# A change to a kernel

A Trainium2 kernel in raw Bass. Each change is traced through the code before it is run; then its result is given, and at the end why.

## The inputs

The reference program's inputs, by name, type and shape:

~~~text
L0_attn_x: float32 [8, 512, 128]
L0_attn_ln_g: float32 [128]
L0_attn_ln_b: float32 [128]
L0_attn_w_xproj: float32 [128, 192]
L0_attn_w_dt: float32 [64, 128]
L0_attn_b_dt: float32 [128]
L0_attn_A_log: float32 [128, 64]
L0_attn_D_ssm: float32 [128]
L0_attn_w_ssm_out: float32 [128, 128]
L0_attn_wq: float32 [128, 128]
L0_attn_wk: float32 [128, 32]
L0_attn_wv: float32 [128, 32]
L0_attn_wo: float32 [128, 128]
L0_attn_rel_bias: float32 [65, 16]
L0_attn_w_wm: float32 [128, 128]
L0_attn_b_wm: float32 [128]
L0_attn_episodic: float32 [1, 512, 16]
L0_attn_w_dc1: float32 [16, 64]
L0_attn_b_dc1: float32 [64]
L0_attn_w_dc2: float32 [64, 128]
L0_attn_b_dc2: float32 [128]
L0_attn_w_imp: float32 [128, 1]
L0_attn_b_imp: float32 [1]
L0_attn_w_conv: float32 [128, 4]
L0_attn_b_conv: float32 [128]
L0_ffn_kernel: float32 [128, 128]
L0_ffn_bias: float32 [128]
L0_ffn_a: float32 [128, 16]
L0_ffn_b: float32 [16, 128]
~~~

## The kernel

This version passes the check below. Parts that the changes do not touch are left out, as marked.

~~~python
from contextlib import ExitStack
import concourse.bass as bass
from concourse import mybir
F32 = mybir.dt.float32
BF16 = mybir.dt.bfloat16
ALU = mybir.AluOpType
ACT = mybir.ActivationFunctionType
AX = mybir.AxisListType
NB = 8
L = 512
D = 128
NT = L // 128
H, KVH, HD = 16, 4, 8
REP = H // KVH
W = 32
NBLK = L // W
HALO = W
LP = L + 2 * HALO
NS = 64
DTR = 64
# ... lines 21 to 24 left out
EPS = 1e-5
MASKED = -1.0e9
BIG = 3.0e38
UNITS = D // 2
GROUPS = UNITS // 4
RW_ATTN, RW_SSM, RW_CONV, RW_MEM, MEM_MIX = 0.2, 0.45, 0.15, 0.2, 0.3
ROUND = 12582912.0
RELPAD = 160
PRE = {n: i for i, n in enumerate(["xaT", "xnT", "dti", "dtpre", "B", "C", "q", "k", "v"])}
MEM = {n: i for i, n in enumerate(["es0", "conv", "es1", "pt0", "es2", "pt1", "es3", "pt2", "pt3"])}
TAIL = {n: i for i, n in enumerate(["proj", "back", "zT", "ffn"])}
N_PRE, N_MEM, N_TAIL = len(PRE), len(MEM), len(TAIL)
JOB_AT = {12: ("t", "back"), 14: ("p", "xaT"), 16: ("p", "xnT"), 18: ("t", "zT"), 20: ("t", "ffn"),
          22: ("p", "dti"), 24: ("p", "dtpre"), 26: ("p", "B"), 28: ("p", "C"), 30: ("m", "es0"),
          36: ("m", "conv"), 38: ("m", "es1"), 41: ("m", "pt0"), 43: ("m", "es2"), 46: ("m", "pt1"),
# ... lines 40 to 45 stand in the diff
      "ln_stats": 3, "ln_aggr": 4, "ln_root": 4, "ln_apply": 11, "scale_xn": 13,
      "softplus_logs": 25, "rounding": 26, "log1p": 26, "dt": 28, "u": 29, "high": 34,
      "r0": 33, "r1": 34, "mid": 39, "lo0": 39, "lo1": 40, "tanh": 37, "gate": 40}
# ... lines 49 to 58 left out
LN = {n: i + 1 for i, n in enumerate(
    ["stats", "aggr", "ve", "r", "vr", "vrr", "ve2", "r2", "xa", "xn"])}
N_LN = len(LN)
SP = {n: i + 1 for i, n in enumerate(
    ["abs", "relu", "exp", "ln", "sum", "lost", "log1p", "dt", "u", "hi0", "hi1", "r0", "r1", "mid0",
     "mid1", "lo0", "lo1"])}
N_SP = len(SP)
# ... lines 66 to 70 left out
N_PROJ = 3 + 4 + REP
N_Q_DMA = KVH * REP
N_V_DMA = 12
def hybrid_block_kernel(nc, x, ln_g, ln_b, w_xproj, w_dt, b_dt, A_log, D_ssm, w_ssm_out, wq, wk, wv,
# ... lines 75 to 77 left out
    with ctx:
        def sb(name, shape, dt=F32):
            return ctx.enter_context(nc.sbuf_tensor(name, shape, dt))
        def sem(name):
            return ctx.enter_context(nc.semaphore(name))
        bank = [ctx.enter_context(nc.psum_tensor(f"bank{i}", [128, 512], F32)) for i in range(8)]
        dtP, uP, yP, sP, ptP, jobP = bank[0:2], bank[2:4], bank[4], bank[5], bank[6], bank[7]
        ident = sb("ident", [128, 128])
        sel_bc = sb("sel_bc", [96, GROUPS, 2, NS], BF16)
        sel_red = sb("sel_red", [128, GROUPS, 32])
        mhalf = sb("mhalf", [128, NT])
        eps_t = sb("eps_t", [128, NT])
        w_dti = sb("w_dti", [D, DTR])
        w_B2 = sb("w_B2", [D, 2, NS])
        w_C2 = sb("w_C2", [D, 2, NS])
        w_dt_s = sb("w_dt_s", [DTR, D])
        wq_s = sb("wq_s", [D, H * HD])
        wv_raw = sb("wv_raw", [D, KVH, HD])
        wk_raw = sb("wk_raw", [D, KVH, HD])
        wk_p = sb("wk_p", [D, KVH, 32])
        wv_p = sb("wv_p", [D, KVH, 32])
        wo_p = sb("wo_p", [128, REP, D])
# ... lines 100 to 105 left out
        g_col, b_col, bdt_col, bconv_col, bwm_col, bdc2_col, dssm_col = (cols[:, i:i + 1] for i in range(7))
# ... lines 107 to 123 left out
        ones_row = sb("ones_row", [1, 128])
# ... lines 125 to 137 left out
        xa = sb("xa", [128, NT, D])
        xn = sb("xn", [128, NT, D])
        xaT = [sb(f"xaT{p}", [D, LP]) for p in range(2)]
        xnT = sb("xnT", [D, L])
        B2 = [sb(f"B2_{p}", [128, L]) for p in range(2)]
        C2 = [sb(f"C2_{p}", [128, L]) for p in range(2)]
        sp_e, sp_r = (t[:, :, :].rearrange("p t d -> p (t d)") for t in (xn, xa))
        sp_l = sb("sp_l", [D, L])
        sp_t = sb("sp_t", [D, L])
        uv = sb("uv", [D, L])
        dti, dtv, res = sp_l[0:DTR, :], sp_t, (sp_e, sp_r)
        parts = [sb(f"parts{i}", [D, 3, L], BF16) for i in range(2)]
        spread = [[sb(f"spread{i}_{p}", [96, 4, L], BF16) for p in range(2)] for i in range(2)]
        qn = sb("qn", [H * HD, L])
        v_tok = sb("v_tok", [128, NT, KVH * 32])
        q4 = sb("q4", [128, NBLK, REP, W])
        k4 = sb("k4", [128, KVH, LP])
        vw = sb("vw", [3 * W, NBLK, KVH, 32])
        dA = sb("dA", [128, 4, L])
        dbx = sb("dbx", [128, 2, L])
        hst = sb("hst", [128, 4, L])
        prod = sb("prod", [128, 8, L])
        yT = sb("yT", [D, L])
# ... lines 161 to 166 left out
        ao4 = sb("ao4", [128, REP, L])
# ... lines 168 to 171 left out
        mprobT = sb("mprobT", [128, 4, L])
        epiT, hidT, decT = mprobT[0:CD, 0, :], mprobT[0:64, 1, :], mprobT[:, 2, :]
        cv_v = sb("cv_v", [D, L])
        cv_a = sb("cv_a", [D, L])
        cs = sb("cs", [D, L])
        fT = sb("fT", [D, L])
# ... lines 178 to 186 left out
        w_first, w_in = sem("w_first"), sem("w_in")
# ... lines 188 to 191 left out
        pool_zeros = sem("pool_zeros")
        w_padded = sem("w_padded")
        w_scaled = sem("w_scaled")
        const_ready = sem("const_ready")
# ... lines 196 to 203 left out
        done = {f: sem(f"{f}_job_done") for f in "pmt"}
        ln_step, sp_step, cv_step, l2_step = sem("ln_step"), sem("sp_step"), sem("cv_step"), sem("l2_step")
        parts_in, q_in, v_in = sem("parts_in"), sem("q_in"), sem("v_in")
# ... lines 207 to 209 left out
        INDEX = {"p": PRE, "m": MEM, "t": TAIL}
        def wait(eng, s, value):
            if isinstance(value, int) and value <= 0:
                return
# ... lines 214 to 219 stand in the diff
            front(0, 0)
            body(0, 0)
            with eng.Fori(0, (NB - 2) // 2) as k:
# ... lines 223 to 228 left out
        def last(B):
            return isinstance(B, int) and B == NB - 1
        INIT = {n: i + 1 for i, n in enumerate(
            ["A_t", "A_e", "A_n", "rel_t", "rel_c",
             "epi_t", "epi_c", "hid", "gelu", "dec", "dec_c", "dec_s", "dec_t", "dec_m",
# ... lines 234 to 239 stand in the diff
            def column(v):
                return v.rearrange("(p a) -> p a", a=1)
            def x_load(b):
                sp.dma_start(x_sb[:, b, :, :], x[b].rearrange("(t p) d -> p t d", p=128)) \
# ... lines 244 to 246 left out
            for dst, src in ((g_col, column(ln_g)), (b_col, column(ln_b)), (w_dti[:, :], w_xproj[:, 0:DTR]),
                             (w_dt_s[:, :], w_dt), (bdt_col, column(b_dt)),
                             (w_B2[:, 0, :], w_xproj[:, DTR:DTR + NS]), (w_B2[:, 1, :], w_xproj[:, DTR:DTR + NS]),
                             (w_C2[:, 0, :], w_xproj[:, DTR + NS:]), (w_C2[:, 1, :], w_xproj[:, DTR + NS:]),
                             (wq_s[:, :], wq), (wk_raw[:, :, :].rearrange("d a b -> d (a b)"), wk),
                             (wv_raw[:, :, :].rearrange("d a b -> d (a b)"), wv)):
                sp.dma_start(dst, src).then_inc(w_first, 16)
                n += 1
                if n == 2:
                    for j in range(2):
                        sp.dma_start(alog2[:, j, :], A_log).then_inc(a_in, 16)
            assert n == N_FIRST_DMA
            sp.dma_start(rel_raw[:, :], rel_bias).then_inc(a_in, 16)
            x_load(1)
            n = 0
            for dst, src in ((bconv_col, column(b_conv)), (bwm_col, column(b_wm)), (bdc2_col, column(b_dc2)),
                             (dssm_col, column(D_ssm)), (wconv_s[:, :], w_conv),
                             (epi[:, :, :], episodic[0].rearrange("(c p) k -> p c k", p=128)),
                             (w_dc1_s[:, :], w_dc1), (bdc1_col[:, :], column(b_dc1)), (w_dc2_s[:, :], w_dc2),
                             (wf[:, :], ffn_w), (fa[:, :], ffn_a), (fb[:, :], ffn_b),
                             (bias_row[:, :], ffn_bias.rearrange("(a n) -> a n", a=1)),
# ... lines 268 to 274 stand in the diff
                    .then_inc(w_in, 16)
                n += 1
            assert n == N_W_DMA
            sp.wait_ge(init, INIT["rel_c"])
            sp.dma_start(rel_dram, relpad[:, :].unsqueeze(1).to_broadcast([H, W, RELPAD])).then_inc(rel_out, 16)
            sp.wait_ge(rel_out, 16)
            flat = rel_dram.rearrange("h q k -> (h q k)")
            for v in range(3):
                for r in range(REP):
                    src = bass.AP(flat.tensor, flat.offset + r * W * RELPAD + W,
                                  [[RELPAD - 1, W], [REP * W * RELPAD, KVH], [1, 3 * W]])
                    sp.dma_start(bias3[r * W:(r + 1) * W, v, :, :], src).then_inc(bias_in, 16)
            def body(B, p):
# ... lines 288 to 292 left out
                if not last(B):
                    front(B + 1, 1 - p)
            def front(B, p):
                wait(sp, u_ready, (B - 1) * UNITS)
                wait(sp, dt_ready, (B - 1) * UNITS)
                for part, made in enumerate(("hi", "mid", "lo")):
                    for i in range(2):
                        wait(sp, sp_step, B * N_SP + SP[f"{made}{i}"])
                        for c in range(4):
                            sp.dma_start(spread[i][p][32 * part:32 * part + 32, c, :],
                                         parts[i][32 * c:32 * c + 32, part, :]).then_inc(parts_in, 16)
                wait(sp, done["p"], job_count("p", B, "q"))
                for g in range(KVH):
                    for r in range(REP):
                        h = g * REP + r
                        sp.dma_start(q4[32 * g:32 * g + HD, :, r, :],
                                     qn[h * HD:(h + 1) * HD, :].rearrange("p (n q) -> p n q", q=W)).then_inc(q_in, 16)
                wait(sp, done["p"], job_count("p", B, "v"))
                for j in range(3):
                    for m in range(4):
                        blocks = [n for n in range(NBLK) if 0 <= n - 1 + j < NBLK and (n - 1 + j) % 4 == m]
                        t0 = (blocks[0] - 1 + j) // 4
                        sp.dma_start(vw[32 * j:32 * j + 32, blocks[0]:blocks[-1] + 1:4, :, :]
                                     .rearrange("p n g h -> p n (g h)"),
                                     v_tok[32 * m:32 * m + 32, t0:t0 + len(blocks), :]).then_inc(v_in, 16)
            def store(B, p):
                wait(sp, out_ready, B + 1)
                dst = out[B] if isinstance(B, int) else out[bass.ds(B, 1)].rearrange("a l d -> (a l) d")
                sp.dma_start(dst.rearrange("(t p) d -> p t d", p=128), outb[:, :, :]).then_inc(out_done, 16)
            run_batches(sp, front, body, store)
            sp.wait_ge(out_done, 16 * NB)
        @block.scalar
        def _(act):
# ... lines 326 to 328 left out
                                           jobP[64 * j:64 * j + 64, 0:D].rearrange("p (g j) -> p g j", j=2)[:, :, j],
                                           ACT.Exp)
            ins.then_inc(init, 1)
# ... lines 332 to 338 stand in the diff
                if s == 0:
                    act.wait_ge(w_in, 16 * N_W_DMA)
                    act.wait_ge(init, INIT["epi_t"])
                    nc.scalar.activation(epiT, jobP[0:CD, :], ACT.Copy).then_inc(init, 1)
                if s == 2:
                    act.wait_ge(init, INIT["hid"])
                    nc.scalar.activation(hidT, jobP[0:64, :], ACT.Gelu, bias=bdc1_col[:, :]).then_inc(init, 1)
                if s == 4:
                    act.wait_ge(init, INIT["dec"])
                    nc.scalar.activation(decT, jobP[:, :], ACT.Identity, bias=bdc2_col).then_inc(init, 1)
                    act.wait_ge(init, INIT["dec_c"])
                    nc.scalar.activation(decTs[:, :], decT, ACT.Copy, scale=float(D) ** -0.5).then_inc(init, 1)
                if s == 6:
                    act.wait_ge(init, INIT["dec_t"])
                    nc.scalar.activation(dec_m[:, :, :].rearrange("p c d -> p (c d)"), jobP[:, :], ACT.Copy,
                                         scale=RW_MEM * MEM_MIX).then_inc(init, 1)
                    nc.scalar.activation(wf_abs[:, :], wf[:, :], ACT.Abs).then_inc(init, 1)
                if s == 10:
                    act.wait_ge(init, INIT["w_bc"])
                    nc.scalar.activation(wsc[:, 0:1], jobP[:, 0:1], ACT.Copy).then_inc(init, 1)
                if s == 12:
                    act.wait_ge(init, INIT["fa_t"])
                    nc.scalar.activation(faT[:, :], jobP[0:RANK, 0:D], ACT.Copy).then_inc(init, 1)
            def scale_xn(B):
                wait(act, ln_step, B * N_LN + LN["xa"])
# ... lines 364 to 395 stand in the diff
                act.wait_ge(sp_step, B * N_SP + SP["exp"])
                nc.scalar.activation(sp_l[:, :], sp_e[:, :], ACT.Ln, bias=1.0).then_inc(sp_step, 1)
                nc.scalar.activation(sp_t[:, :], sp_e[:, :], ACT.Copy, bias=1.0).then_inc(sp_step, 1)
            def high_parts(B):
                wait(act, parts_in, B * 16 * N_PARTS_DMA)
                wait(act, sp_step, B * N_SP + SP["u"])
                for i, v in enumerate((dtv, uv)):
                    nc.scalar.activation(parts[i][:, 0, :], v[:, :], ACT.Copy).then_inc(sp_step, 1)
            def mid_parts(B):
                wait(act, sp_step, B * N_SP + SP["r1"])
                for i in range(2):
                    nc.scalar.activation(parts[i][:, 1, :], res[i][:, :], ACT.Copy).then_inc(sp_step, 1)
            def front(B, p):
                scale_xn(B)
                for name in PRE:
                    if name == "B":
                        softplus_logs(B)
                    if name == "q":
# ... lines 414 to 420 stand in the diff
                i, q = divmod(s, 4)
                wait(act, dt_ready, B * UNITS + s + 1)
                wait(act, scan_done, B * UNITS + s - 3)
                g = GROUPS * q + i
                nc.scalar.activation(dA[:, s % 4, :], dtP[s % 2][:, :], ACT.Exp, scale=A_rep[:, g:g + 1]) \
                    .then_inc(exp_done, 1)
            def y_copy(B):
                wait(act, red_done, (B + 1) * GROUPS)
                wait(act, ready["t"], B * N_TAIL)
                nc.scalar.activation(yT[:, :], yP[:, :], ACT.Copy).then_inc(y_evac, 1)
            def probabilities(B, k, half):
# ... lines 432 to 434 left out
                for g in (2 * half, 2 * half + 1):
                    ins = nc.scalar.activation(prob[:, k % 4, g, :], s_sb[:, k % 2, g, :], ACT.Exp,
                                               bias=nmax[:, k % 2, g:g + 1], scale=-1.0, accum_out=psum_r[:, k % 4, g:g + 1])
                if half == 1:
                    ins.then_inc(p_exp, 1)
            def probT_copy(B, k):
                wait(act, pt_ready, B * NBLK + k + 1)
                wait(act, pv_ready, B * NBLK + k)
                nc.scalar.activation(probT[:, :, :].rearrange("p g t -> p (g t)"), ptP[0:3 * W, :], ACT.Copy) \
                    .then_inc(pt_evac, 1)
            def ao_copy(B, k):
# ... lines 446 to 448 left out
                nc.scalar.activation(ao4[:, :, k * W:(k + 1) * W],
                                     ptP[:, 0:128].rearrange("p (r q) -> p r q", r=REP), ACT.Copy).then_inc(ao_evac, 1)
            def mem_exp(B, t):
# ... lines 452 to 454 left out
                ins = nc.scalar.activation(mprob[:, t % 2, :], jobP[:, :], ACT.Exp, bias=mmx[:, t:t + 1],
# ... lines 456 to 458 left out
                act.sem_inc(done["m"], 1)
            def memT_copy(B, t):
# ... lines 461 to 463 left out
                nc.scalar.activation(mprobT[:, :, t * 128:(t + 1) * 128],
                                     jobP[:, :].rearrange("p (c t) -> p c t", c=4), ACT.Copy).then_inc(done["m"], 1)
            def conv_bias(B):
                wait_job(act, "m", B, "conv")
                nc.scalar.activation(cv_v[:, :], jobP[:, :], ACT.Identity, bias=bconv_col).then_inc(cv_step, 1)
                act.wait_ge(cv_step, B * N_CV + CV["v"])
                act.sem_inc(done["m"], 1)
            def conv_tanh(B):
                nc.scalar.activation(cv_a[:, :], cv_v[:, :], ACT.Tanh, scale=0.5).then_inc(cv_step, 1)
            def proj_copy(B):
                wait_job(act, "t", B, "proj")
                nc.scalar.activation(fT[:, :], jobP[:, :], ACT.Identity, bias=bwm_s[:, :]).then_inc(done["t"], 1)
            def zT_copy(B):
                wait_job(act, "t", B, "zT")
                nc.scalar.activation(zT[:, :], jobP[:, :], ACT.Copy).then_inc(done["t"], 1)
            def empty_job(fam, name, B, p):
                if fam == "p":
                    if not last(B):
                        pre_job(name, B + 1, 1 - p)
                elif name == "zT":
                    if not first(B):
                        zT_copy(B - 1)
                elif name == "conv":
                    conv_bias(B)
                elif name[:2] == "pt":
                    memT_copy(B, int(name[2]))
            def body(B, p):
                for s in range(UNITS):
                    if s + AHEAD < UNITS:
                        unit_exp(B, s + AHEAD)
                    elif not last(B):
# ... lines 495 to 519 left out
                    if not last(B):
# ... lines 521 to 530 left out
                proj_copy(B)
                zT_copy(B)
            run_batches(act, front, body, tail)
# ... lines 534 to 552 stand in the diff
                    wait(pe, done["p"], job_count("p", 0, "v"))
                    transposes([epi[:, c, :] for c in range(4)], CD, 128).then_inc(init, 1)
                if s == 2:
                    pe.wait_ge(init, INIT["epi_c"])
                    mm(jobP[0:64, :], w_dc1_s[:, :], epiT, start=True, stop=True).then_inc(init, 1)
                if s == 4:
                    pe.wait_ge(init, INIT["gelu"])
                    mm(jobP[:, :], w_dc2_s[:, :], hidT, start=True, stop=True).then_inc(init, 1)
# ... lines 561 to 563 left out
                if s == 8:
                    pe.wait_ge(init, INIT["w_max"])
                    nc.tensor.transpose(jobP[0:1, 0:D], wmax[:, :], ident[:, :]).then_inc(init, 1)
                if s == 10:
                    pe.wait_ge(init, INIT["w_max1"])
                    mm(jobP[:, 0:1], ones_row[:, :], wmax1[:, :], start=True, stop=True).then_inc(init, 1)
                if s == 12:
                    pe.wait_ge(init, INIT["w_q3"])
                    nc.tensor.transpose(jobP[0:RANK, 0:D], fa[:, :], ident[:, :]).then_inc(init, 1)
                if s == 13:
                    pe.wait_ge(init, INIT["fa_c"])
                    mm(jobP[:, 0:D], faT[:, :], fb[:, :], start=True, stop=True).then_inc(init, 1)
# ... lines 576 to 579 left out
            def fill(fam, B, name):
                if before[0] is not None:
                    f, b, n = before[0]
                    wait(pe, done[f], job_count(f, b, n))
# ... lines 584 to 615 stand in the diff
                wait(pe, dbx_done, B * UNITS + s - 1)
                mm(uP[s % 2][:, :], sel_bc[:, i, :, :].rearrange("k j n -> k (j n)"), spread[1][p][:, q, :],
                   start=True, stop=True).then_inc(u_ready, 1)
            def unit_dt(B, p, s):
                i, q = divmod(s, 4)
                if s == 0:
                    wait(pe, parts_in, (B + 1) * 16 * N_PARTS_DMA)
                wait(pe, exp_done, B * UNITS + s - 1)
                mm(dtP[s % 2][:, :], sel_bc[:, i, :, :].rearrange("k j n -> k (j n)"), spread[0][p][:, q, :],
# ... lines 625 to 631 stand in the diff
            def y_start(B, p):
                if first(B):
                    pe.wait_ge(w_scaled, 1)
                wait(pe, y_evac, B)
                mm(yP[:, :], ddiag[:, :], xaT[p][:, HALO:HALO + L], start=True, stop=False,
                   skip_group_check=True).then_inc(y_started, 1)
            def reduce_group(B, i):
                wait(pe, prod_done, B * UNITS + 4 * i + 4)
                for q in range(4):
                    ins = mm(yP[32 * q:32 * q + 32, :], sel_red[:, i, :], prod[:, (i % 2) * 4 + q, :], start=False,
                             stop=(i == GROUPS - 1), skip_group_check=True)
                ins.then_inc(red_done, 1)
            def scores(B, p, k):
                if k == 0:
                    wait(pe, done["p"], job_count("p", B, "k"))
                    wait(pe, q_in, (B + 1) * 16 * N_Q_DMA)
                wait(pe, s_max, B * NBLK + k)
                mm(sP[:, 0:KVH * 3 * W], q4[:, k, :, :].rearrange("p r q -> p (r q)"), k4[:, :, k * W:k * W + 3 * W],
                   start=True, stop=True).then_inc(s_ready, 1)
            def prob_transposes(B, k):
                wait(pe, p_norm, B * NBLK + k + 1)
                wait(pe, ao_evac, B * NBLK + k)
                for g in range(KVH):
                    ins = nc.tensor.transpose(ptP[0:3 * W, g * 128:(g + 1) * 128], prob[:, k % 4, g, :], ident[:, :])
                ins.then_inc(pt_ready, 1)
            def values(B, p, k):
# ... lines 658 to 660 left out
                for g in range(KVH):
                    ins = mm(ptP[32 * g:32 * g + 32, 0:128], vw[:, k, g, :], probT[:, g, :], start=True, stop=True)
                ins.then_inc(pv_ready, 1)
            def conv_tap(B, p, tap):
                if tap == 0:
                    fill("m", B, "conv")
                o = HALO - (TAPS - 1) + tap
                ins = mm(jobP[:, :], convdiag[:, tap, :], xaT[p][:, o:o + L], start=(tap == 0), stop=(tap == TAPS - 1))
                if tap == TAPS - 1:
                    filled(ins, "m", B, "conv")
            def mem_job(name, B, p):
                fill("m", B, name)
                if name[:2] == "es":
                    t = int(name[2])
                    ins = mm(jobP[:, :], xaT[p][:, HALO + t * 128:HALO + (t + 1) * 128], decTs[:, :], start=True,
# ... lines 676 to 681 left out
            def project(B, p, n):
                if n == 0:
                    fill("t", B, "proj")
                    ins = mm(jobP[:, :], w_x[:, :], xaT[p][:, HALO:HALO + L], start=True, stop=False)
                elif n == 1:
                    wait(pe, cv_step, (B + 1) * N_CV)
                    ins = mm(jobP[:, :], cs_id[:, :], cs[:, :], start=False, stop=False)
                elif n < 6:
                    wait(pe, done["m"], job_count("m", B, "pt3"))
                    ins = mm(jobP[:, :], dec_m[:, n - 2, :], mprobT[:, n - 2, :], start=False, stop=False)
                elif n < 10:
                    wait(pe, ao_evac, (B + 1) * NBLK)
                    ins = mm(jobP[:, :], wo_p[:, n - 6, :], ao4[:, n - 6, :], start=False, stop=False)
                else:
                    wait(pe, y_evac, B + 1)
                    ins = mm(jobP[:, :], w_ssm[:, :], yT[:, :], start=False, stop=True)
                    filled(ins, "t", B, "proj")
            def tail_job(name, B, p):
                fill("t", B, name)
                if name == "back":
                    wait(pe, done["t"], job_count("t", B, "proj"))
                    ins = transposes([fT[:, t * 128:(t + 1) * 128] for t in range(NT)], 128, 128)
                elif name == "zT":
                    wait(pe, l2_step, B * N_L2 + L2["z"])
                    ins = transposes([z[:, t, :] for t in range(NT)], 128, 128)
                else:
                    wait(pe, done["t"], job_count("t", B, "zT"))
                    for t in range(NT):
                        mm(jobP[:, t * D:(t + 1) * D], zT[:, t * 128:(t + 1) * 128], W2[:, :], start=True,
                           stop=False)
                        ins = mm(jobP[:, t * D:(t + 1) * D], ones_row[:, :], bias_row[:, :], start=False, stop=True)
                filled(ins, "t", B, name)
            def body(B, p):
                before[0] = ("p", B, "v")
                for s in range(UNITS):
                    if s < UNITS - 1:
                        unit_u(B, p, s + 1)
                    elif not last(B):
# ... lines 720 to 722 left out
                    elif not last(B):
# ... lines 724 to 726 left out
                    else:
                        if s == AT["reduce"]:
                            reduce_group(B - 1, GROUPS - 1)
                        if 0 <= s - AT["project"] < N_PROJ:
                            project(B - 1, 1 - p, s - AT["project"])
# ... lines 732 to 744 left out
                    tap = s - JOB_SLOT["conv"] + TAPS - 1
# ... lines 746 to 748 left out
                    if fam == "t" and not first(B):
                        tail_job(name, B - 1, 1 - p)
                    if fam == "p" and not last(B):
# ... lines 752 to 759 stand in the diff
                for name in ("back", "zT", "ffn"):
                    tail_job(name, B, p)
            run_batches(pe, front, body, tail)
# ... lines 763 to 772 stand in the diff
                    v.memset(bias3[:, 0, :, 0:W], -MASKED)
                    v.memset(bias3[:, 2, :, 2 * W:3 * W], -MASKED).then_inc(bias_done, 1)
                    dve.wait_ge(bias_done, 1)
                if s == 2:
                    dve.wait_ge(w_in, 16 * N_W_DMA)
                    v.tensor_scalar(wo_p[:, :, :], wo_p[:, :, :], RW_ATTN, None, ALU.mult)
                    v.tensor_scalar(w_ssm[:, :], w_ssm[:, :], RW_SSM, None, ALU.mult)
                    v.scalar_tensor_tensor(w_x[:, :], w_x[:, :], RW_MEM, ident[:, :], ALU.mult, ALU.add)
                    v.tensor_scalar(cs_id[:, :], ident[:, :], 0.5 * RW_CONV, None, ALU.mult)
                    v.tensor_scalar(bwm_s[:, :], bwm_col, RW_MEM, None, ALU.mult)
                    v.tensor_scalar(ddiag[:, :], ident[:, :], dssm_col, None, ALU.mult).then_inc(w_scaled, 1)
                    for k in range(TAPS):
                        ins = v.tensor_scalar(convdiag[:, k, :], ident[:, :], wconv_s[:, k:k + 1], None, ALU.mult)
# ... lines 786 to 792 left out
                if s == 10:
# ... lines 794 to 796 left out
                    v.tensor_scalar(wsc[:, 1:2], wsc[:, 3:4], 7.0, None, ALU.mult)
                    v.tensor_scalar(wsc[:, 2:3], wsc[:, 0:1], 1.0 / 7.0, None, ALU.mult).then_inc(init, 1)
                    dve.wait_ge(init, INIT["w_s"])
                    v.tensor_scalar(wf_abs[:, :], wf[:, :], wsc[:, 1:2], ROUND, ALU.mult, ALU.add).then_inc(init, 1)
                    dve.wait_ge(init, INIT["w_q1"])
                    v.tensor_scalar(wf_abs[:, :], wf_abs[:, :], ROUND, 7.0, ALU.subtract, ALU.min).then_inc(init, 1)
                    dve.wait_ge(init, INIT["w_q2"])
                    v.tensor_scalar(wf_abs[:, :], wf_abs[:, :], -8.0, wsc[:, 2:3], ALU.max, ALU.mult).then_inc(init, 1)
                if s == 13:
                    dve.wait_ge(init, INIT["ab"])
                    v.tensor_tensor(W2[:, :], wf_abs[:, :], jobP[:, 0:D], ALU.add).then_inc(init, 1)
# ... lines 808 to 816 left out
            def ln_aggr(B):
# ... lines 818 to 821 left out
                v.tensor_scalar(ve[:, :], mv[:, :, 1], EPS, None, ALU.add).then_inc(ln_step, 1)
# ... lines 823 to 826 left out
            def ln_apply(B):
                dve.wait_ge(ln_step, B * N_LN + LN["r2"])
                for t in range(NT):
                    ins = v.tensor_scalar(xa[:, t, :], xin(B)[:, t, :], mv[:, t, 0:1], rr[:, t:t + 1], ALU.subtract,
                                          ALU.mult)
                ins.then_inc(ln_step, 1)
            def softplus_rounding(B):
                dve.wait_ge(sp_step, B * N_SP + SP["sum"])
                v.scalar_tensor_tensor(sp_t[:, :], sp_t[:, :], 1.0, sp_e[:, :], ALU.subtract, ALU.subtract) \
                    .then_inc(sp_step, 1)
            def front(B, p):
                ln_stats(B)
# ... lines 839 to 845 stand in the diff
                wait(dve, u_ready, B * UNITS + s + 1)
                wait(dve, scan_done, B * UNITS + s - 1)
                v.tensor_tensor(dbx[:, s % 2, :], uP[s % 2][:, :], B2[p][:, :], ALU.mult).then_inc(dbx_done, 1)
            def unit_scan(B, s):
# ... lines 850 to 852 left out
                v.tensor_tensor_scan(hst[:, s % 4, :], dA[:, s % 4, :], dbx[:, s % 2, :], 0.0, ALU.mult,
                                     ALU.add).then_inc(scan_done, 1)
# ... lines 855 to 857 left out
            def bias_and_max(B, k):
                row = 0 if k == 0 else 2 if k == NBLK - 1 else 1
                for g in range(KVH):
                    ins = v.tensor_tensor_reduce(s_sb[:, k % 2, g, :], sP[:, g * 3 * W:(g + 1) * 3 * W],
                                                 bias3[:, row, g, :], 1.0, BIG, ALU.add, ALU.min,
# ... lines 863 to 871 left out
            def mem_norm(B, t):
# ... lines 873 to 875 left out
                v.tensor_scalar(mprob[:, t % 2, :], mprob[:, t % 2, :], minv[:, t:t + 1], None, ALU.mult) \
                    .then_inc(m_norm, 1)
            def conv_gate(B):
                wait(dve, cv_step, B * N_CV + CV["tanh"])
                wait(dve, ready["t"], B * N_TAIL - N_TAIL + 1)
                v.scalar_tensor_tensor(cs[:, :], cv_a[:, :], 1.0, cv_v[:, :], ALU.add, ALU.mult).then_inc(cv_step, 1)
            def residual(B):
                wait_job(dve, "t", B, "back")
                v.tensor_tensor(x1[:, :, :], jobP[:, :].rearrange("p (t d) -> p t d", t=NT), xin(B), ALU.add) \
                    .then_inc(l2_step, 1)
                dve.wait_ge(l2_step, B * N_L2 + L2["x1"])
                dve.sem_inc(done["t"], 1)
# ... lines 888 to 892 left out
            def aggr2(B):
# ... lines 894 to 897 left out
                v.tensor_scalar(vz[:, :], mv2[:, :, 1], EPS, None, ALU.add).then_inc(l2_step, 1)
# ... lines 899 to 904 left out
            def output(B):
# ... lines 906 to 910 left out
                dve.sem_inc(done["t"], 1)
            def body(B, p):
                for s in range(UNITS):
                    if s == AT["ln_aggr"] and not last(B):
# ... lines 915 to 948 left out
                    if not last(B):
# ... lines 950 to 963 left out
                output(B)
            run_batches(dve, front, body, tail)
# ... lines 966 to 1036 stand in the diff
                    wait(pool, red_done, B * GROUPS + s // 4 - 1)
                g.tensor_tensor(prod[:, s % 8, :], hst[:, s % 4, :], C2[p][:, :], ALU.mult).then_inc(prod_done, 1)
            def prob_norm(B, k):
                wait(pool, p_inv, B * NBLK + k + 1)
                g.tensor_tensor(prob[:, k % 4, :, :], prob[:, k % 4, :, :],
                                pinv[:, k % 4, :].unsqueeze(2).to_broadcast([128, KVH, 3 * W]), ALU.mult) \
                    .then_inc(p_norm, 1)
            def root2(B):
                wait(pool, l2_step, B * N_L2 + L2["ve"])
                g.tensor_tensor(rz[:, :], vz[:, :], mhalf[:, :], ALU.pow).then_inc(l2_step, 1)
            def body(B, p):
                for s in range(UNITS):
# ... lines 1049 to 1054 left out
                            root2(B - 1)
                    if not last(B):
                        if 0 <= s - AT["ln_root"] < 5:
# ... lines 1058 to 1067 stand in the diff
_INS = ["L0_attn_x", "L0_attn_ln_g", "L0_attn_ln_b", "L0_attn_w_xproj", "L0_attn_w_dt", "L0_attn_b_dt",
        "L0_attn_A_log", "L0_attn_D_ssm", "L0_attn_w_ssm_out", "L0_attn_wq", "L0_attn_wk", "L0_attn_wv",
        "L0_attn_wo", "L0_attn_rel_bias", "L0_attn_w_wm", "L0_attn_b_wm", "L0_attn_episodic", "L0_attn_w_dc1",
        "L0_attn_b_dc1", "L0_attn_w_dc2", "L0_attn_b_dc2", "L0_attn_w_conv", "L0_attn_b_conv", "L0_ffn_kernel",
        "L0_ffn_bias", "L0_ffn_a", "L0_ffn_b"]
def kernel(**inputs):
# ... lines 1074 to 1084 left out
    out = nc.dram_tensor("out_0_dram", (NB, L, D), F32, kind="ExternalOutput").ap()
# ... lines 1086 to 1088 left out
~~~

## The check

Each version is built for the chip and then run in the instruction-level simulator with its race detector on. The run must end, and the outputs must be finite and agree with the reference within bounds. A version can fail by a data race, a semaphore race, a deadlock, NaN or inf, wrong values, a read of memory that it has not written, or a refusal by the build. The simulator fills memory that was never written with NaN and refuses most reads of bytes that still belong to an earlier tile. The race detector takes semaphore waits and drains, with what follows from them, as order. Queue order serves between TensorE's matmuls and transposes, except in the row-tile case below; on another engine it does not order a compute instruction's write after an earlier compute instruction's read, whatever the distance. It also counts as data races, when nothing orders them, two engines on one PSUM bank and 32-partition quadrant, reads included; two matmuls from different row tiles of one tiling mode into one bank and quadrant; and two Pool instructions in which different Q7 cores both read or both write the same 16 partitions, the cores being counted from each operand's start partition. A wait on an engine's compute instruction covers its earlier compute instructions. Most reads of SBUF or PSUM bytes last written under another tensor's name are refused, padding included.

## Change 1, to the kernel above

~~~diff
--- before.py
+++ after.py
@@ -40,6 +40,7 @@
           48: ("m", "es3"), 51: ("m", "pt2"), 53: ("p", "q"), 55: ("m", "pt3"), 57: ("p", "k"),
           62: ("p", "v")}
 EMPTY_LAG = 0
+N_EARLY = 6
 JOB_SLOT = {name: s for s, (_, name) in JOB_AT.items()}
 AT = {"project": 0, "reduce": 3, "y_start": 6, "y_copy": 5, "proj_copy": 10, "residual": 13, "aggr2": 14,
       "root2": 13, "normalise2": 16, "output": 20,
@@ -214,6 +215,8 @@
             eng.wait_ge(s, value)
         def job_count(fam, B, name):
             return B * COUNT[fam] + INDEX[fam][name] + 1
+        def job_bank(front, name):
+            return bank[4 + PRE[name] % 4] if front else jobP
         def wait_job(eng, fam, B, name):
             wait(eng, ready[fam], job_count(fam, B, name))
         def run_batches(eng, front, body, tail):
@@ -234,6 +237,23 @@
              "w_abs", "w_max", "w_maxt", "w_max1", "w_bc", "w_c", "w_r", "w_s", "w_q1", "w_q2", "w_q3",
              "fa_t", "fa_c", "ab", "W2"])}
         N_FIRST_DMA, N_W_DMA = 12, 19
+        def softplus_step(eng, B, name):
+            steps = {"log1p": (sp_l, sp_l, sp_t, ALU.subtract),
+                     "dt": (dtv, sp_l, sp_r, ALU.add),
+                     "u": (uv, dtv, xnT, ALU.mult)}
+            o, a, b, op = steps[name]
+            wait(eng, sp_step, B * N_SP + SP[name] - 1)
+            eng.tensor_tensor(o[:, :], a[:, :], b[:, :], op).then_inc(sp_step, 1)
+        def part_step(eng, B, name):
+            i = int(name[-1])
+            v = (dtv, uv)[i]
+            if name[0] == "r":
+                wait(eng, sp_step, B * N_SP + SP["hi1"] + i)
+                eng.tensor_tensor(res[i][:, :], v[:, :], parts[i][:, 0, :], ALU.subtract).then_inc(sp_step, 1)
+            else:
+                wait(eng, sp_step, B * N_SP + SP["mid1"] + i)
+                eng.tensor_tensor(parts[i][:, 2, :], res[i][:, :], parts[i][:, 1, :], ALU.subtract) \
+                    .then_inc(sp_step, 1)
         block = ctx.enter_context(nc.Block())
         @block.sync
         def _(sp):
@@ -268,7 +288,7 @@
                              (w_ssm[:, :], w_ssm_out), (w_x[:, :], w_wm)):
                 sp.dma_start(dst, src).then_inc(w_in, 16)
                 n += 1
-            sp.wait_ge(const_ready, 1)
+            sp.wait_ge(const_ready, 2)
             for g in range(KVH):
                 sp.dma_start(wo_p[32 * g:32 * g + HD, :, :],
                              wo[g * REP * HD:(g + 1) * REP * HD, :].rearrange("(r h) e -> h r e", r=REP)) \
@@ -332,7 +352,7 @@
             act.wait_ge(init, INIT["A_e"])
             nc.scalar.activation(A_rep[:, :], A_rep[:, :], ACT.Copy, scale=-1.0).then_inc(init, 1)
             act.wait_ge(init, INIT["rel_t"])
-            act.wait_ge(const_ready, 2)
+            act.wait_ge(const_ready, 1)
             nc.scalar.activation(relpad[:, W:W + 2 * W + 1], jobP[0:H, 0:2 * W + 1], ACT.Copy,
                                  scale=-1.0).then_inc(init, 1)
             def setup_step(s):
@@ -364,32 +384,33 @@
                 for t in range(NT):
                     ins = nc.scalar.activation(xn[:, t, :], xa[:, t, :], ACT.Copy, scale=rr2[:, t:t + 1])
                 ins.then_inc(ln_step, 1)
-            def pre_job(name, B, p):
+            def pre_job(name, B, p, front=False):
+                job = job_bank(front, name)
                 wait_job(act, "p", B, name)
                 if name == "xaT":
-                    ins = nc.scalar.activation(xaT[p][:, HALO:HALO + L], jobP[:, :], ACT.Copy)
+                    ins = nc.scalar.activation(xaT[p][:, HALO:HALO + L], job[:, :], ACT.Copy)
                 elif name == "xnT":
-                    ins = nc.scalar.activation(xnT[:, :], jobP[:, :], ACT.Identity, bias=b_col, scale=g_col)
+                    ins = nc.scalar.activation(xnT[:, :], job[:, :], ACT.Identity, bias=b_col, scale=g_col)
                 elif name == "dti":
-                    ins = nc.scalar.activation(dti[:, :], jobP[0:DTR, :], ACT.Copy)
+                    ins = nc.scalar.activation(dti[:, :], job[0:DTR, :], ACT.Copy)
                 elif name in "BC":
-                    ins = nc.scalar.activation((B2 if name == "B" else C2)[p][:, :], jobP[:, :], ACT.Copy)
+                    ins = nc.scalar.activation((B2 if name == "B" else C2)[p][:, :], job[:, :], ACT.Copy)
                 elif name == "dtpre":
-                    nc.scalar.activation(sp_e[:, :], jobP[:, :], ACT.Abs, bias=bdt_col).then_inc(sp_step, 1)
-                    nc.scalar.activation(sp_r[:, :], jobP[:, :], ACT.Relu, bias=bdt_col).then_inc(sp_step, 1)
+                    nc.scalar.activation(sp_e[:, :], job[:, :], ACT.Abs, bias=bdt_col).then_inc(sp_step, 1)
+                    nc.scalar.activation(sp_r[:, :], job[:, :], ACT.Relu, bias=bdt_col).then_inc(sp_step, 1)
                     act.wait_ge(sp_step, B * N_SP + SP["relu"])
                     act.sem_inc(done["p"], 1)
                     return
                 elif name == "k":
                     for g in range(KVH):
                         ins = nc.scalar.activation(k4[32 * g:32 * g + 32, g, HALO:HALO + L],
-                                                   jobP[32 * g:32 * g + 32, :], ACT.Copy)
+                                                   job[32 * g:32 * g + 32, :], ACT.Copy)
                 elif name == "v":
                     wait(act, v_in, B * 16 * N_V_DMA)
-                    ins = nc.scalar.activation(v_tok[:, :, :].rearrange("p t h -> p (t h)"), jobP[:, :], ACT.Copy)
+                    ins = nc.scalar.activation(v_tok[:, :, :].rearrange("p t h -> p (t h)"), job[:, :], ACT.Copy)
                 else:
                     wait(act, q_in, B * 16 * N_Q_DMA)
-                    ins = nc.scalar.activation(qn[:, :], jobP[:, :], ACT.Copy, scale=-float(HD) ** -0.5)
+                    ins = nc.scalar.activation(qn[:, :], job[:, :], ACT.Copy, scale=-float(HD) ** -0.5)
                 ins.then_inc(done["p"], 1)
             def softplus_logs(B):
                 nc.scalar.activation(sp_e[:, :], sp_e[:, :], ACT.Exp, scale=-1.0).then_inc(sp_step, 1)
@@ -414,7 +435,7 @@
                         high_parts(B)
                     if name == "k":
                         mid_parts(B)
-                    pre_job(name, B, p)
+                    pre_job(name, B, p, front=True)
                 for s in range(AHEAD):
                     unit_exp(B, s)
             def unit_exp(B, s):
@@ -534,19 +555,17 @@
         @block.tensor
         def _(pe):
             mm = nc.tensor.matmul
-            def transposes(srcs, rows, step):
+            def transposes(srcs, rows, step, job=jobP):
                 for c, src in enumerate(srcs):
-                    ins = nc.tensor.transpose(jobP[0:rows, c * step:(c + 1) * step], src, ident[:, :])
+                    ins = nc.tensor.transpose(job[0:rows, c * step:(c + 1) * step], src, ident[:, :])
                 return ins
-            pe.wait_ge(const_ready, 2)
+            pe.wait_ge(const_ready, 1)
             pe.wait_ge(a_in, 16 * 3)
             nc.tensor.transpose(jobP[:, 0:D], alog2[:, :, :].rearrange("p j n -> p (j n)"), ident[:, :]).then_inc(init, 1)
             pe.wait_ge(init, INIT["A_n"])
             nc.tensor.transpose(jobP[0:H, 0:2 * W + 1], rel_raw[:, :], ident[0:2 * W + 1, 0:2 * W + 1]).then_inc(init, 1)
             pe.wait_ge(init, INIT["rel_c"])
-            pe.wait_ge(const_ready, 4)
             pe.wait_ge(w_first, 16 * N_FIRST_DMA)
-            pe.wait_ge(w_padded, 1)
             def setup_step(s):
                 if s == 0:
                     pe.wait_ge(w_in, 16 * N_W_DMA)
@@ -584,32 +603,36 @@
             def filled(ins, fam, B, name):
                 ins.then_inc(ready[fam], 1)
                 before[0] = (fam, B, name)
-            def pre_job(name, B, p):
-                fill("p", B, name)
+            def pre_job(name, B, p, front=False):
+                job = job_bank(front, name)
+                if not front:
+                    fill("p", B, name)
+                elif PRE[name] >= 4:
+                    pe.wait_ge(done["p"], PRE[name] - 3)
                 if name == "xaT":
                     wait(pe, ln_step, B * N_LN + LN["xa"])
-                    ins = transposes([xa[:, t, :] for t in range(NT)], 128, 128)
+                    ins = transposes([xa[:, t, :] for t in range(NT)], 128, 128, job)
                 elif name == "xnT":
                     wait(pe, ln_step, B * N_LN + LN["xn"])
-                    ins = transposes([xn[:, t, :] for t in range(NT)], 128, 128)
+                    ins = transposes([xn[:, t, :] for t in range(NT)], 128, 128, job)
                 elif name == "dti":
                     wait(pe, done["p"], job_count("p", B, "xnT"))
-                    ins = mm(jobP[0:DTR, :], w_dti[:, :], xnT[:, :], start=True, stop=True)
+                    ins = mm(job[0:DTR, :], w_dti[:, :], xnT[:, :], start=True, stop=True)
                 elif name == "dtpre":
                     wait(pe, done["p"], job_count("p", B, "dti"))
-                    ins = mm(jobP[:, :], w_dt_s[:, :], dti[:, :], start=True, stop=True)
+                    ins = mm(job[:, :], w_dt_s[:, :], dti[:, :], start=True, stop=True)
                 elif name in "BC":
                     w = w_B2 if name == "B" else w_C2
-                    ins = mm(jobP[:, :], w[:, :, :].rearrange("d j n -> d (j n)"), xnT[:, :], start=True, stop=True)
+                    ins = mm(job[:, :], w[:, :, :].rearrange("d j n -> d (j n)"), xnT[:, :], start=True, stop=True)
                 elif name == "k":
-                    ins = mm(jobP[:, :], wk_p[:, :, :].rearrange("d g h -> d (g h)"), xaT[p][:, HALO:HALO + L],
+                    ins = mm(job[:, :], wk_p[:, :, :].rearrange("d g h -> d (g h)"), xaT[p][:, HALO:HALO + L],
                              start=True, stop=True)
                 elif name == "v":
                     for t in range(NT):
-                        ins = mm(jobP[:, t * 128:(t + 1) * 128], xaT[p][:, HALO + t * 128:HALO + (t + 1) * 128],
+                        ins = mm(job[:, t * 128:(t + 1) * 128], xaT[p][:, HALO + t * 128:HALO + (t + 1) * 128],
                                  wv_p[:, :, :].rearrange("d g h -> d (g h)"), start=True, stop=True)
                 else:
-                    ins = mm(jobP[:, :], wq_s[:, :], xaT[p][:, HALO:HALO + L], start=True, stop=True)
+                    ins = mm(job[:, :], wq_s[:, :], xaT[p][:, HALO:HALO + L], start=True, stop=True)
                 filled(ins, "p", B, name)
             def unit_u(B, p, s):
                 i, q = divmod(s, 4)
@@ -625,7 +648,10 @@
                    start=True, stop=True).then_inc(dt_ready, 1)
             def front(B, p):
                 for name in PRE:
-                    pre_job(name, B, p)
+                    if name == "k":
+                        pe.wait_ge(w_padded, 1)
+                        pe.wait_ge(const_ready, 3)
+                    pre_job(name, B, p, front=True)
                 for s in range(AHEAD):
                     unit_dt(B, p, s)
                 unit_u(B, p, 0)
@@ -752,8 +778,10 @@
                         pre_job(name, B + 1, 1 - p)
                     if fam == "m" and name != "conv":
                         mem_job(name, B, p)
+                    if last(B) and 0 < s - JOB_SLOT["pt3"] <= N_EARLY:
+                        project(B, p, s - JOB_SLOT["pt3"] - 1)
             def tail(B, p):
-                for n in range(N_PROJ - 1):
+                for n in range(N_EARLY, N_PROJ - 1):
                     project(B, p, n)
                 reduce_group(B, GROUPS - 1)
                 project(B, p, N_PROJ - 1)
@@ -763,10 +791,11 @@
         @block.vector
         def _(dve):
             v = nc.vector
-            dve.wait_ge(const_ready, 2)
-            dve.wait_ge(w_first, 16 * N_FIRST_DMA)
-            v.tensor_copy(wv_p[:, :, 0:HD], wv_raw[:, :, :])
-            v.tensor_copy(wk_p[:, :, 0:HD], wk_raw[:, :, :]).then_inc(w_padded, 1)
+            def pad_weights():
+                dve.wait_ge(const_ready, 2)
+                dve.wait_ge(w_first, 16 * N_FIRST_DMA)
+                v.tensor_copy(wv_p[:, :, 0:HD], wv_raw[:, :, :])
+                v.tensor_copy(wk_p[:, :, 0:HD], wk_raw[:, :, :]).then_inc(w_padded, 1)
             def setup_step(s):
                 if s == 0:
                     dve.wait_ge(bias_in, 16 * 3 * REP)
@@ -839,7 +868,12 @@
                 ln_stats_there(B)
                 ln_aggr(B)
                 ln_apply(B)
+                pad_weights()
                 softplus_rounding(B)
+                for name in ("log1p", "dt", "u"):
+                    softplus_step(v, B, name)
+                for name in ("r0", "r1", "lo0", "lo1"):
+                    part_step(v, B, name)
             def unit_input(B, p, s):
                 if s == 0:
                     wait(dve, done["p"], job_count("p", B, "C"))
@@ -966,71 +1000,54 @@
         @block.gpsimd
         def _(pool):
             g = nc.gpsimd
-            g.memset(wo_p[:, :, :], 0.0).then_inc(const_ready, 1)
-            g.memset(ident[:, :], 0.0)
-            g.memset(sel_bc[:, :, :, :], 0.0)
-            g.memset(sel_red[:, :, :], 0.0)
-            g.memset(wv_p[:, :, :], 0.0)
-            g.memset(q4[:, :, :, :], 0.0)
-            g.memset(wk_p[:, :, :], 0.0)
-            g.memset(ones_row[:, :], 1.0)
+            g.memset(eps_t[:, :], EPS)
+            g.memset(mhalf[:, :], -0.5)
             g.memset(relpad[:, :], -MASKED)
-            g.memset(eps_t[:, :], EPS)
-            g.memset(mhalf[:, :], -0.5).then_inc(pool_zeros, 1)
+            g.memset(ident[:, :], 0.0).then_inc(pool_zeros, 1)
             pool.wait_ge(pool_zeros, 1)
             g.affine_select(out=ident[:, :], in_=ident[:, :], compare_op=ALU.not_equal, fill=1.0, base=0,
                             pattern=[[-1, 128]], channel_multiplier=1).then_inc(const_ready, 1)
-            pool.wait_ge(const_ready, 2)
-            turn = 1
-            for part in range(3):
-                rows = sel_bc[32 * part:32 * part + 32, :, :, :]
-                g.affine_select(out=rows, in_=rows, compare_op=ALU.not_equal, fill=1.0, base=0,
-                                pattern=[[-2, GROUPS], [-1, 2], [0, NS]], channel_multiplier=1) \
-                    .then_inc(pool_zeros, 1)
-                turn += 1
+            def other_constants():
+                g.memset(wo_p[:, :, :], 0.0)
+                g.memset(wv_p[:, :, :], 0.0)
+                g.memset(wk_p[:, :, :], 0.0).then_inc(const_ready, 1)
+                g.memset(k4[:, :, :], 0.0)
+                for p in range(2):
+                    g.memset(xaT[p][:, 0:HALO], 0.0)
+                    g.memset(xaT[p][:, HALO + L:LP], 0.0)
+                g.memset(sel_bc[:, :, :, :], 0.0)
+                g.memset(sel_red[:, :, :], 0.0)
+                g.memset(q4[:, :, :, :], 0.0)
+                g.memset(vw[:, :, :, :], 0.0)
+                g.memset(ones_row[:, :], 1.0).then_inc(pool_zeros, 1)
+                turn = 2
                 pool.wait_ge(pool_zeros, turn)
-            for j in range(2):
-                rows = sel_red[64 * j:64 * j + 64, :, :]
-                g.affine_select(out=rows, in_=rows, compare_op=ALU.not_equal, fill=1.0, base=-j,
-                                pattern=[[-2, GROUPS], [1, 32]], channel_multiplier=0).then_inc(pool_zeros, 1)
-                turn += 1
-                pool.wait_ge(pool_zeros, turn)
-            g.memset(k4[:, :, :], 0.0)
-            g.memset(vw[:, :, :, :], 0.0)
-            for p in range(2):
-                g.memset(xaT[p][:, 0:HALO], 0.0)
-                ins = g.memset(xaT[p][:, HALO + L:LP], 0.0)
-            ins.then_inc(const_ready, 2)
+                for part in range(3):
+                    rows = sel_bc[32 * part:32 * part + 32, :, :, :]
+                    g.affine_select(out=rows, in_=rows, compare_op=ALU.not_equal, fill=1.0, base=0,
+                                    pattern=[[-2, GROUPS], [-1, 2], [0, NS]], channel_multiplier=1) \
+                        .then_inc(pool_zeros, 1)
+                    turn += 1
+                    pool.wait_ge(pool_zeros, turn)
+                for j in range(2):
+                    rows = sel_red[64 * j:64 * j + 64, :, :]
+                    ins = g.affine_select(out=rows, in_=rows, compare_op=ALU.not_equal, fill=1.0, base=-j,
+                                          pattern=[[-2, GROUPS], [1, 32]], channel_multiplier=0)
+                    if j == 0:
+                        ins.then_inc(pool_zeros, 1)
+                        turn += 1
+                        pool.wait_ge(pool_zeros, turn)
+                ins.then_inc(const_ready, 1)
             def ln_root_step(B, n):
                 o, a, b, op = ((rr, ve[:, :], mhalf, ALU.pow), (vr, mv[:, :, 1], rr, ALU.mult),
                                (vr, vr[:, :], rr, ALU.mult), (vr, vr[:, :], eps_t, ALU.add),
                                (rr2, vr[:, :], mhalf, ALU.pow))[n]
                 wait(pool, ln_step, B * N_LN + LN["ve"] + n)
                 g.tensor_tensor(o[:, :], a, b[:, :], op).then_inc(ln_step, 1)
-            def softplus_step(B, name):
-                steps = {"log1p": (sp_l, sp_l, sp_t, ALU.subtract),
-                         "dt": (dtv, sp_l, sp_r, ALU.add),
-                         "u": (uv, dtv, xnT, ALU.mult)}
-                o, a, b, op = steps[name]
-                wait(pool, sp_step, B * N_SP + SP[name] - 1)
-                g.tensor_tensor(o[:, :], a[:, :], b[:, :], op).then_inc(sp_step, 1)
-            def part_step(B, name):
-                i = int(name[-1])
-                v = (dtv, uv)[i]
-                if name[0] == "r":
-                    wait(pool, sp_step, B * N_SP + SP["hi1"] + i)
-                    g.tensor_tensor(res[i][:, :], v[:, :], parts[i][:, 0, :], ALU.subtract).then_inc(sp_step, 1)
-                else:
-                    wait(pool, sp_step, B * N_SP + SP["mid1"] + i)
-                    g.tensor_tensor(parts[i][:, 2, :], res[i][:, :], parts[i][:, 1, :], ALU.subtract) \
-                        .then_inc(sp_step, 1)
             def front(B, p):
                 for n in range(5):
                     ln_root_step(B, n)
-                for name in ("log1p", "dt", "u"):
-                    softplus_step(B, name)
-                for name in ("r0", "r1", "lo0", "lo1"):
-                    part_step(B, name)
+                other_constants()
             def unit_product(B, p, s):
                 wait(pool, scan_done, B * UNITS + s + 1)
                 if s % 4 == 0:
@@ -1058,10 +1075,10 @@
                             ln_root_step(B + 1, s - AT["ln_root"])
                         for name in ("log1p", "dt", "u"):
                             if s == AT[name]:
-                                softplus_step(B + 1, name)
+                                softplus_step(g, B + 1, name)
                         for name in ("r0", "r1", "lo0", "lo1"):
                             if s == AT[name]:
-                                part_step(B + 1, name)
+                                part_step(g, B + 1, name)
             def tail(B, p):
                 root2(B)
             run_batches(pool, front, body, tail)
~~~

### Trace

**1. Hunks in order.**
- Adds `N_EARLY = 6`.
- `job_bank`: during the front, the nine "p" jobs rotate over PSUM banks 4 to 7.
- `softplus_step` and `part_step` take an engine argument; semaphore `sp_step`; buffers `sp_l`, `sp_t`, `uv`, `xa`/`xn` views, `parts`.
- SP waits `const_ready` 2 before the `wo_p` DMAs. ACT waits 1 before `relpad`.
- ACT `pre_job` reads the rotating bank in the front.
- PE waits `const_ready` 1 at its start; the waits for 4 and `w_padded` leave. Its front `pre_job` uses the rotating bank and waits `done["p"]`.
- PE front waits `w_padded` 1 and `const_ready` 3 at "k".
- PE last batch runs `project` 0 to 5 early on `jobP`.
- DVE: `pad_weights` moves behind `ln_apply`; the front gains seven tensor steps.
- Pool: most memsets and selects move into `other_constants`, after the five root steps; `q4`, `k4`, `vw`, `xaT` halos, `sel_bc`, `sel_red` and `ones_row` are among them.

**2. Bank rotation.** Indices 0 to 8 give xaT 4, xnT 5, dti 6, dtpre 7, B 4, C 5, q 6, k 7, v 4. The reuse wait is `pe.wait_ge(done["p"], PRE[name] - 3)`: B waits 1 (xaT copied), C 2, q 3, k 4, v 5 (B copied). ACT increments in `PRE` order, dtpre through `act.sem_inc` after `act.wait_ge(sp_step, ... SP["relu"])`. Each count therefore names the previous reader of that bank. The setup transposes used bank 7, and PE waited `INIT["rel_c"]` after them. The rotation closes.

**3. Handover to the bodies.** Bank 5 becomes `sP`; `scores` waits for done k, count 8, beyond C at 6. Bank 6 becomes `ptP`, whose first transposes follow a score, past q at 7. Bank 7 is next used by setup step 0 after `wait(pe, done["p"], job_count("p", 0, "v"))`. Bank 4 becomes `yP`: `y_start` itself does not wait for v, but that step-0 wait precedes it if it is issued at slot `AT["y_start"]` = 6. The placing lines are left out. Nothing printed contradicts this.

**4. Softplus chain on DVE, B = 0.** Rounding waits 5 and gives 6. log1p waits 6 and gives 7, dt waits 7 and gives 8, u waits 8 and gives 9. ACT `high_parts` waits 9 and gives 10, 11. r0 waits 11, r1 waits 12. ACT `mid_parts` waits 13 and gives 14, 15. lo0 waits 15, lo1 waits 16, ending at 17 = `N_SP`. dt overwrites `sp_t` only after log1p's read is waited for. r0 overwrites `sp_e` after the rounding read, r1 overwrites `sp_r` after dt. All operands are SBUF starting at partition 0, so the Trainium skill's VectorE page, which warns about two SBUF inputs starting in different quadrants, raises no hang here. The chain closes.

**5. Does the late Pool block make a cycle?** Pool's root steps need `LN["ve"]`, which DVE gives before `ln_apply`. `ln_apply` waits `r2`, given by Pool's root steps. Then Pool runs `other_constants` with waits on its own `pool_zeros` only: 2, then 3, 4, 5 for `sel_bc`, 6 for the first `sel_red`. DVE's `const_ready` 2 comes from the `wk_p` memset. SP waits 2 after issuing the x, `w_first` and `rel_raw` loads. No cycle. `const_ready` totals 3, which is the value PE's wait asks for.

**6. Weights.** `wo_p`, `wv_p` and `wk_p` memsets all stand at or before increment 2. SP and DVE both wait 2 before writing those buffers. PE reads `wk_p` and `wv_p` after `w_padded`. `relpad`, `eps_t`, `mhalf` and `ident` are covered by `const_ready` 1 or `pool_zeros` 1. These close.

**7. Buffers zeroed after increment 2: who writes them next?** The order after `wk_p` is `k4`, halos, `sel_bc`, `sel_red`, `q4`, `vw`, `ones_row`, the selects, then `const_ready` 3. The only waiter on 3 is PE, under `if name == "k"`.
- `k4`: ACT's copy waits `ready["p"]` of k, from a PE matmul issued after that wait. Ordered.
- `vw`: SP waits done v, later than k. Ordered.
- `sel_bc`, halos, `ones_row`: read by PE after the wait. Ordered.
- `q4`: SP writes it by DMA after `wait(sp, done["p"], job_count("p", B, "q"))`, count 7. `PRE` has q at 6 and k at 7, so PE issues q before it waits for 3. This one stays open.

**8. Is `q4` ordered by another route?** Before its `q4` DMAs SP has waited for `const_ready` 2, `rel_c`, `rel_out`, `sp_step` up to 17 and done q.
- `const_ready` 2 covers Pool only up to the `wk_p` memset.
- `rel_c` follows ACT's wait for `const_ready` 1.
- `sp_step` 17 is DVE lo1. Behind it are ACT `mid_parts`, which runs before ACT's k copy, and DVE `pad_weights`, which waits 2 only.
- done q follows ACT `high_parts` and PE's q job. That job waits `done["p"]` 3 and reads `wq_s` and `xaT`.
- `u_ready` and `dt_ready` at B = 0 have negative values and return.

`pool_zeros` is waited on only by Pool in the printed lines. The Pool front has no other increment between `q4` and `const_ready` 3. So `g.memset(q4[:, :, :, :], 0.0)` and the DMA to `q4[32 * g:32 * g + HD, :, r, :]` write the same bytes with nothing between them. In the old kernel the `q4` memset preceded `const_ready` 1's successors, and PE waited for 4 before any front job.

**9. Could timing hide it?** The softplus chain may well outlast the memset, so the values may be right. The detector takes order from waits and drains, and neither exists here. The pair is unordered on every schedule.

**10. Pool cores.** The last `sel_red` select starts at partition 64 and is not waited for on Pool directly. The next Pool work, `unit_product`, waits `scan_done` 1, which follows PE's dt matmul after `const_ready` 3. Ordered.

**11. Early projection, last batch.** pt3 sits at slot 55, so slots 56 to 61 run n = 0 to 5, and the tail runs n = 6 to 9, then 10. `fill` waits for pt3's copy, and n = 1 waits for the conv steps, whose gate is at slot 40. The "p" jobs at 57 and 62 are skipped in the last batch, so `jobP` stays with this group. It closes.

**12. Weighing.** The bank rotation, the DVE chain and the early projection hold. The fault is the `q4` zeroing moved behind `const_ready` 2, while the sole wait for 3 sits at k, one job too late for the q DMAs. The forecast is a data race in SBUF between the Pool memset and SP's `q4` DMAs in the first front.

Verdict before the run: it fails with a data race (chance of passing: 5 in 100).

### Result

The version failed with a data race.

~~~text
RaceCondition: Single-core race (core 0)
WRITE(q4) without proper synchronization with prior op WRITE(q4) which is Pool instruction #26, but this WRITE is only synchronized with Pool instructions through #18. The current op is SDMA packets on HWDGE queue of SP (qSPDynamicHW) engines 0,1,2,3,4,5,6,7 (#73 on engine 0).
Prior Instruction I-9165 :  PL Memset out=[dt.float32@q4_set:[[2048, 128], [1, 2048]]] mode=Const constant=0 
Current Instruction I-135 :  SP DMACopy wait:S[p_job_done]>=7 out=[dt.float32@q4_set:[[2048, 8], [128, 16], [1, 32]]] in=[dt.float32@qn_set:[[512, 8], [32, 16], [1, 32]]] queue=qSPDynamicHW mode=Copy oob_is_err=True cce_op=AluOpType.bypass single_packet=False ant_dge_precooked=False  update:S[q_in]+=16
~~~

## Trying a fix

Steps 7 and 8 found it: Pool #26 is the `q4` memset, and #18 is the `wk_p` memset that gives `const_ready` 2. `S[p_job_done]>=7` adds nothing later. Waiting at "q" orders SP's DMAs; `k4` and `vw` stay ordered.

~~~diff
--- before.py
+++ after.py
@@ -649,5 +649,5 @@
             def front(B, p):
                 for name in PRE:
-                    if name == "k":
+                    if name == "q":
                         pe.wait_ge(w_padded, 1)
                         pe.wait_ge(const_ready, 3)
~~~

PE's q matmul now follows `const_ready` 3, ACT's copy follows that matmul, and SP waits for that copy, so the `q4` memset is ordered before the DMAs. Neither `other_constants` nor `pad_weights` waits for q, so no cycle arises and no count changes. A second race behind the first one remains possible, since the early projection and the later batches lie behind this stop; the handover of bank 4 rests on left-out lines. Chance of passing: 88 in 100.

The patched version passed the check.

The run confirms that ordering PE's q job after `const_ready` 3 removes the race. The patched version was not run on a chip. The fault is cured, and of the change only the place of the two waits is altered, from k to q. `pe.wait_ge(w_padded, 1)` moves along although q reads neither `wk_p` nor `wv_p`, so q loses its freedom to start before Pool's last select and the weight padding. The forecast's doubt on bank 4 rests on left-out lines.

## Why change 1 failed

The rule, stated by the check, is that waits, drains and what follows from them are order. Before the change PE waited for `const_ready` 2 at its start and for 4 before its first front job, so each later count of `done["p"]` carried the `q4` memset to SP.

A chip has nothing that orders the two either. A memset landing after the DMA would zero queries. The Trainium skill's architecture overview calls unsynced concurrent access to the same memory a real hazard.

The trace in hindsight. The forecast before the first run was right. Steps 7 and 8 decided it, and they hold: the wait for 3 sat one job after q. Step 3 left the placing of `y_start` to left-out lines. The patched version's pass settles that doubt for the simulator, and it shows the bank rotation, the DVE chain and the early projection passing together, since it keeps all of them. The suggestion in step 9 that timing might keep the values right was not tested.

To carry over. When setup memsets are moved behind an earlier semaphore increment, list for each buffer its first writer as well as its first reader, DMAs included, and check that a chain of waits leads from the memset to each. A job count carries that order if the job is issued after a wait that covers the memset; a direct wait on a count given by the memset or by a later compute instruction of its engine serves as well.
